# A change to a kernel

A Trainium2 kernel in raw Bass for eight cores. Each change is traced through the code before it is run; then its result is given, and at the end why.

## The inputs

From the reference program:

~~~python
kernel_name = 'mk_decoder_preln_d2_seqx_r4_1bd807'
~~~

The reference program's inputs, by name, type and shape, before any split over the cores:

~~~text
x: float32 [8, 256, 256]
ctx_1024: float32 [8, 77, 256]
mask_1x1xSxS2_fk1: float32 [1, 1, 256, 77]
L0_attn_w_qkv: float32 [768, 256]
L0_attn_b_qkv: float32 [768]
L0_attn_qn_w: float32 [16]
L0_attn_kn_w: float32 [16]
L0_attn_w_proj: float32 [256, 256]
L0_attn_b_proj: float32 [256]
L0_xattn_Wq: float32 [256, 256]
L0_xattn_Wk: float32 [256, 256]
L0_xattn_Wv: float32 [256, 256]
L0_xattn_gq: float32 [16]
L0_xattn_bq: float32 [16]
L0_xattn_gk: float32 [16]
L0_xattn_bk: float32 [16]
L0_xattn_Wo: float32 [256, 256]
L0_xattn_bo: float32 [256]
L0_ffn_centroids: float32 [16, 256]
L0_ffn_expert_biases: float32 [16]
L0_ffn_Wr: float32 [16, 256, 256]
L0_ffn_br: float32 [16, 256]
L0_ffn_Ws: float32 [2, 256, 256]
L0_ffn_bs: float32 [2, 256]
L1_attn_Wq: float32 [256, 256]
L1_attn_bq: float32 [256]
L1_attn_Wk: float32 [256, 256]
L1_attn_bk: float32 [256]
L1_attn_Wv: float32 [256, 256]
L1_attn_bv: float32 [256]
L1_attn_Wo: float32 [256, 256]
L1_attn_bo: float32 [256]
L1_attn_head_mask: float32 [16]
L1_xattn_wq_w: float32 [256, 256]
L1_xattn_wq_b: float32 [256]
L1_xattn_wk_w: float32 [256, 256]
L1_xattn_wk_b: float32 [256]
L1_xattn_wv_w: float32 [256, 256]
L1_xattn_wv_b: float32 [256]
L1_xattn_dense_w: float32 [256, 256]
L1_xattn_dense_b: float32 [256]
L1_ffn_sim_matrix: float32 [256, 8]
L1_ffn_gates: float32 [8]
L1_ffn_q_proj: float32 [8, 256, 128]
L1_ffn_k_proj: float32 [8, 256, 128]
L1_ffn_v_proj: float32 [8, 256, 128]
L1_ffn_o_proj: float32 [8, 128, 256]
~~~

## The kernel

This version passes the check below. Parts that the changes do not touch are left out, as marked.

~~~python
import numpy as np
from contextlib import ExitStack
import concourse.bass as bass
from concourse import mybir
fp32 = mybir.dt.float32
fp32r = mybir.dt.float32r
bf16 = mybir.dt.bfloat16
ALU = mybir.AluOpType
ACT = mybir.ActivationFunctionType
AX = mybir.AxisListType
CORES = 8
S, C = 256, 256
SK = 77
H, DH = 16, 16
P = 128
T = S // P
CT = C // P
HG = 4
G = H // HG
# ... lines 20 to 22 left out
N_ROUTED, N_ATTN = 16, 8
TILES_OF = (slice(0, 1), slice(1, 3))
NORM_EPS = 1e-12
ROW = 4 * C
# ... lines 27 to 32 left out
def wait_apart(engine):
    engine.nop(nofuse=True)
class Layer:
    def __init__(self, sync, gpsimd, tensor, scalar, vector):
        self.sync, self.gpsimd, self.tensor, self.scalar, self.vector = sync, gpsimd, tensor, scalar, vector
def tile(t):
    return slice(t * P, (t + 1) * P)
def heads(g):
    return slice(g * HG, (g + 1) * HG)
class Norm:
    def __init__(self, nc, shared, layer, scaled=False):
        self.nc, self.shared, self.scaled = nc, shared, scaled
        self.tiles = T * layer
        self.xc, self.xc_t, self.rstd = shared.xc, shared.xc_t, shared.rstd
    def moments(self, dve, t):
        nc, shared, n = self.nc, self.shared, self.tiles + t + 1
# ... lines 49 to 54 left out
        nc, shared = self.nc, self.shared
# ... lines 56 to 61 left out
    def scale(self, pool):
        nc, shared = self.nc, self.shared
        for t in range(T):
            n = self.tiles + t + 1
            pool.wait_ge(shared.moments_done, n)
            nc.gpsimd.tensor_scalar(shared.var_eps[:, t:t + 1], shared.mean_var[:, t, 1:2], LN_EPS, None, ALU.add).then_inc(shared.var_eps_done, 1)
            pool.wait_ge(shared.var_eps_done, n)
            nc.gpsimd.tensor_tensor(shared.rstd[:, t:t + 1], shared.var_eps[:, t:t + 1], shared.neg_half[:, 0:1], ALU.pow).then_inc(shared.rstd_done, 1)
            pool.wait_ge(shared.rstd_done, n)
    def scale_quickly(self, act, t):
        nc, shared, n = self.nc, self.shared, self.tiles + t + 1
# ... lines 73 to 84 left out
    def wait_transposed(self, engine, t):
        engine.wait_ge(self.shared.xc_t_done, self.tiles + t + 1)
    def wait_scaled(self, engine, t):
        engine.wait_ge(self.shared.rstd_done, self.tiles + t + 1)
# ... lines 89 to 98 left out
BEFORE_IN_PLACE = {6: 2, 7: 3, 10: 4, 11: 6, 8: 7, 9: 10, 14: 11, 15: 8, 12: 9, 13: 14}
PLACE_OF_SCORES = tuple(f"s{n % 3}" for n in range(12)) + ("s0", "m0", "m1", "m2")
# ... lines 101 to 107 stand in the diff
        def sb(n, shape, dt=fp32):
            return ctx.enter_context(nc.sbuf_tensor(f"{name}_{n}", shape, dt))
        def ps(n, shape, dt=fp32):
            return ctx.enter_context(nc.psum_tensor(f"{name}_{n}", shape, dt))
        def signal(n):
            shared.signals.append(nc.alloc_semaphore(f"{name}_{n}"))
            return shared.signals[-1]
        xn_t, rstd = norm.xc_t, norm.rstd
# ... lines 116 to 145 left out
        attn_bank = [weighed_bank[:, 0, :], weighed_bank[:, 0, :], weighed_bank[:, 0, :], place["s1"][:, 0, :]]
# ... lines 147 to 174 left out
        if normed:
            sq_done = signal("sq_done")
# ... lines 177 to 186 left out
        def gpsimd(pool):
# ... lines 188 to 196 left out
            if normed:
                wait_late(pool)
                nc.gpsimd.tensor_tensor(key_gain[:, :], gains[:, 0:2], gains[:, 2:3].broadcast_to([P, 2]), ALU.mult).then_inc(key_gain_done, 1)
# ... lines 200 to 202 left out
            if not normed:
                wait_values(pool)
                pool.wait_ge(v_copied, 1)
# ... lines 206 to 211 stand in the diff
                for c in range(CT):
                    last = nc.tensor.matmul(qk_bank[t][:, :, :].rearrange("p a s -> p (a s)"), xn_t[:, c, tile(t)],
                                            wqkv[:, c, 0:2 * C], start=(c == 0), stop=(c == CT - 1))
                last.then_inc(qk_in_psum, 1)
            def transpose_qk(t):
                pe.wait_ge(qk_scaled, t + 1)
                for m in range(CT):
                    for which, bank, in_psum in ((1, k_t_bank[m], k_t_in_psum), (0, q_t_bank[m], q_t_in_psum)):
                        nc.tensor.transpose(bank[:, tile(t)], qk[:, t, which, tile(m)], shared.ident[:, :]).then_inc(in_psum, 1)
            def project_features(m, which):
                bank, in_psum = ((q_t_bank[m], q_t_in_psum), (k_t_bank[m], k_t_in_psum))[which]
# ... lines 223 to 385 left out
        def scalar(act):
            def square(t):
                act.wait_ge(qk_done, t + 1)
                nc.scalar.activation(qk_sq[:, t, :], qk[:, t].rearrange("p a c -> p (a c)"), ACT.Square).then_inc(sq_done, 1)
# ... lines 390 to 467 left out
            reciprocal(2)
# ... lines 469 to 474 stand in the diff
                norm.wait_scaled(dve, t)
                nc.vector.scalar_tensor_tensor(qk[:, t], qk_bank[t][:, :, :], rstd[:, t:t + 1], biases[:, 0:2 * C].rearrange("p (a c) -> p a c", a=2),
                                               ALU.mult, ALU.add).then_inc(qk_done, 1)
            def mean_squares(t):
                dve.wait_ge(sq_done, t + 1)
# ... lines 480 to 503 left out
            def max_parts(g):
# ... lines 505 to 507 left out
                high, low = (max_columns[:, g, :, :, n] for n in range(2))
# ... lines 509 to 547 left out
            maximum(15)
            denominator(0)
# ... lines 550 to 558 stand in the diff
            divide(3)
            finish_layer(nc, dve, x, out_bank, out_in_psum, x_done, following)
        return Layer(sync, gpsimd, tensor, scalar, vector)
def finish_layer(nc, dve, x, out_bank, out_in_psum, x_done, following):
    for t in range(T):
        dve.wait_ge(out_in_psum, t + 1)
        nc.vector.tensor_tensor(x[:, t, :], out_bank[t], x[:, t, :], ALU.add).then_inc(x_done, 1)
# ... lines 566 to 572 left out
class NormedContextKeys:
    def __init__(self, nc, shared, name, wkv, wq, wait, wait_wq, gain, offset):
        self.wait, self.wait_wq = wait, wait_wq
        self.nc, self.shared, self.wkv, self.wq, self.gain, self.offset = nc, shared, wkv, wq, gain, offset
        self.k_t, self.v = shared.ctx_k_t, shared.ctx_v
        self.in_psum, self.copied, self.worked, self.normed, self.k_t_in_psum, self.k_t_done = (
            nc.alloc_semaphore(f"{name}_{n}") for n in
            ("kv_in_psum", "kv_copied", "kv_worked", "k_normed", "k_t_in_psum", "ctx_k_t_done"))
# ... lines 581 to 589 left out
        ops, shared = self.nc.gpsimd, self.shared
# ... lines 591 to 624 left out
        wq = self.wq[:, :, :].rearrange("p c (h d) -> p (c h) d", d=DH)
# ... lines 626 to 643 left out
class ContextKeys:
    def __init__(self, nc, shared, name, wkv, wait, columns, values_bias):
        self.nc, self.shared, self.wkv, self.wait, self.columns, self.values_bias = nc, shared, wkv, wait, columns, values_bias
        self.k_t, self.v = shared.next_ctx_k_t, shared.next_ctx_v
        self.ones_done, self.in_psum, self.copied = (nc.alloc_semaphore(f"{name}_{n}") for n in ("ctx_ones_done", "kv_in_psum", "kv_copied"))
# ... lines 649 to 651 left out
    def project(self, pe, bank):
# ... lines 653 to 659 left out
        self.nc.tensor.matmul(bank[0:SK, C:2 * C], self.shared.ones[0:1, 0:SK], self.values_bias, start=False, stop=True).then_inc(self.in_psum, 1)
    def copy(self, dve, bank):
        dve.wait_ge(self.in_psum, 1)
        for m in range(CT):
            for e in range(2):
                self.nc.vector.tensor_scalar(self.k_t[:, e, m, :], bank[:, m * SK:(m + 1) * SK], self.shared.parity[:, e:e + 1],
                                             self.columns[:, m, 1 + e:2 + e], ALU.mult, ALU.add).then_inc(self.copied, 1)
        dve.wait_ge(self.ones_done, 1)
# ... lines 668 to 674 stand in the diff
    k_t, v = keys.k_t, keys.v
    with ExitStack() as ctx:
        def sb(n, shape, dt=fp32):
            return ctx.enter_context(nc.sbuf_tensor(f"{name}_{n}", shape, dt))
        def ps(n, shape, dt=fp32):
            return ctx.enter_context(nc.psum_tensor(f"{name}_{n}", shape, dt))
        def signal(n):
            shared.signals.append(nc.alloc_semaphore(f"{name}_{n}"))
            return shared.signals[-1]
        xn_t, rstd = norm.xc_t, norm.rstd
# ... lines 685 to 711 left out
        attn_bank = [pair_bank[0][:, 0, 0:S], pair_bank[0][:, 1, 0:S], tile_bank[0][:, 0:S], tile_bank[1][:, 0:S]] if masked else [b[:, 0:S] for b in 2 * q_bank]
# ... lines 713 to 731 left out
        else:
            sq_done = signal("sq_done")
# ... lines 734 to 738 left out
        def shift(engine, g):
            flat = "p t h s -> p (t h) s"
            return engine.tensor_tensor(shifted[:, g].rearrange(flat), masked_scores[:, g].rearrange(flat),
                                        neg_max[:, g].rearrange("p t h -> p (t h)").unsqueeze(2).broadcast_to([P, T * HG, SK]), ALU.add)
        def sync(sp):
# ... lines 744 to 749 stand in the diff
                pool.wait_ge(shifted_done, G - 1)
                router.unit_columns(pool)
# ... lines 752 to 883 left out
        def scalar(act):
            def square(t):
                act.wait_ge(q_in_psum, t + 1)
                norm.wait_scaled(act, t)
                nc.scalar.activation(q_sq[:, t, :], q_bank[t][:, 0:C], ACT.Square, scale=rstd[:, t:t + 1]).then_inc(sq_done, 1)
# ... lines 889 to 902 left out
            def reciprocals(n, first, last):
# ... lines 904 to 906 left out
                nc.scalar.activation(den[:, first:last], log_den[:, first:last], ACT.Exp, scale=-1.0).then_inc(recip_done, 1)
            if masked:
                router.square(act)
                for t in range(T):
                    norm.scale_quickly(act, t)
# ... lines 912 to 917 stand in the diff
                exponentials(2)
                exponentials(3)
                reciprocals(2, 1, 3)
                reciprocals(3, 3, 4)
            else:
                w_split.wait(act)
# ... lines 924 to 999 left out
BANKS = 4
EARLY_PAIRS = 2
ADDED_AT = 10
class ExpertWeights:
    def __init__(self, nc, weights, high, low, wait):
        self.nc, self.weights, self.high, self.low, self.wait = nc, weights, high, low, wait
        self.high_done = nc.alloc_semaphore("f0_w_high_done")
        self.low_done = nc.alloc_semaphore("f0_w_low_done")
    def round_high(self, act, pair):
        self.nc.scalar.activation(self.high[pair], self.weights[pair], ACT.Copy).then_inc(self.high_done, 1)
    def take_low(self, pool, pair):
        pool.wait_ge(self.high_done, pair + 1)
        self.nc.gpsimd.tensor_tensor(self.low[pair], self.weights[pair], self.high[pair].bitcast(fp32), ALU.subtract).then_inc(self.low_done, 1)
        pool.wait_ge(self.low_done, pair + 1)
def shared_and_routed_experts(nc, shared, name, norm, following, wait_weights, wait_shared, w_split, centroids, bias, ws, wb, at_end):
# ... lines 1015 to 1017 left out
    with ExitStack() as ctx:
        def sb(n, shape, dt=fp32):
            return ctx.enter_context(nc.sbuf_tensor(f"{name}_{n}", shape, dt))
        def ps(n, shape, dt=fp32):
            return ctx.enter_context(nc.psum_tensor(f"{name}_{n}", shape, dt))
        def signal(n):
            shared.signals.append(nc.alloc_semaphore(f"{name}_{n}"))
            return shared.signals[-1]
        xc, u_t, rstd = norm.xc, norm.xc_t, norm.rstd
        u_high = sb("u_high", [P, CT, S], fp32r)
        u_low = sb("u_low", [P, CT, S], fp32r)
        w_high, w_low = w_split.high, w_split.low
        for pair in range(EARLY_PAIRS, PAIRS):
            w_high.append(sb(f"w_high{pair}", [P, CT, 2 * C], fp32r)[:, :, :])
            w_low.append(sb(f"w_low{pair}", [P, CT, 2 * C], fp32r)[:, :, :])
        logits = sb("logits", [P, T, N_ROUTED])
# ... lines 1034 to 1038 left out
        top = sb("top", [P, T, 8])
        best_two = sb("best_two", [P, T, 8])
        others = sb("others", [P, T, N_ROUTED + 6])
# ... lines 1042 to 1046 left out
        u_t_bank = [expert_bank[BANKS - T + t][:, 0:C].rearrange("p (c s) -> p c s", c=CT) for t in range(T)]
# ... lines 1048 to 1052 left out
        u_high_done = signal("u_high_done")
        u_low_done = signal("u_low_done")
# ... lines 1055 to 1061 left out
        best_two_done = signal("best_two_done")
        others_done = signal("others_done")
# ... lines 1064 to 1162 left out
        def vector(dve):
            def take_u_low(t):
                dve.wait_ge(u_high_done, t + 1)
                nc.vector.tensor_tensor(u_low[:, :, tile(t)], u_t_bank[t], u_high[:, :, tile(t)].bitcast(fp32), ALU.subtract)\
                    .then_inc(u_low_done, 1)
# ... lines 1168 to 1231 left out
            for n in range(USES):
# ... lines 1233 to 1238 left out
                if n >= USES - T:
                    dve.wait_ge(pair_added, n + 1)
                    following.moments(dve, n - USES + T)
            for t in range(T):
# ... lines 1243 to 1248 stand in the diff
        self.sq_done, self.in_psum, self.floor_done, self.norm_done, self.sim_done, self.gate_done = (
            nc.alloc_semaphore(f"router_{n}") for n in ("sq_done", "in_psum", "floor_done", "norm_done", "sim_done", "gate_done"))
    def square(self, act):
        self.wait(act)
        self.nc.scalar.activation(self.shared.sim_sq[:, :, :], self.sim[:, :, :], ACT.Square).then_inc(self.sq_done, 1)
        self.nc.scalar.activation(self.gate[:, :], self.gate[:, :], ACT.Exp, scale=-1.0).then_inc(self.gate_done, 1)
    def norms(self, pe):
# ... lines 1256 to 1268 left out
    def unit_columns(self, pool):
        pool.wait_ge(self.floor_done, 1)
        self.nc.gpsimd.tensor_tensor(self.shared.sim_norm[:, :], self.shared.sim_norm[:, :], self.shared.neg_half[:, 0:N_ATTN], ALU.pow)\
            .then_inc(self.norm_done, 1)
        pool.wait_ge(self.norm_done, 1)
# ... lines 1274 to 1280 stand in the diff
        def sb(n, shape, dt=fp32):
            return ctx.enter_context(nc.sbuf_tensor(f"{name}_{n}", shape, dt))
        def ps(n, shape, dt=fp32):
            return ctx.enter_context(nc.psum_tensor(f"{name}_{n}", shape, dt))
        def signal(n):
# ... lines 1286 to 1305 stand in the diff
        gated_used = sb("gated_used", [P, T, N_ATTN])
        masked_logits = sb("masked_logits", [P, T, N_ATTN])
# ... lines 1308 to 1311 left out
        weights = sb("weights", [P, T, N_ATTN])
# ... lines 1313 to 1321 left out
        attn_t = sb("attn_t", [P, S])
        acc = sb("acc", [P, T, C])
        ring = [ps(f"ring{n}", [P, 4 * P]) for n in range(RING)]
        qk_t_bank = ps("qk_t_bank", [P, 2, S])
        route_bank = ps("route_bank", [P, 4, P])
# ... lines 1327 to 1345 stand in the diff
        fallback_done = signal("fallback_done")
        experts_done = signal("experts_done")
# ... lines 1348 to 1356 left out
        ring_used = signal("ring_used")
# ... lines 1358 to 1372 left out
        def sync(sp):
            for t in range(T):
                sp.wait_ge(ring_used, PROJECTED + PAIRS * (t + 1))
# ... lines 1376 to 1392 stand in the diff
                norm.wait_transposed(pe, T - 1)
                pe.wait_ge(router.sim_done, 1)
                for t in range(T):
                    for c in range(CT):
                        last = nc.tensor.matmul(logits_bank[:, t, :], u_t[:, c, tile(t)], sim[:, c, :], start=(c == 0), stop=(c == CT - 1))
# ... lines 1398 to 1409 stand in the diff
                if t == 1:
                    pe.wait_ge(qk_t_done, 1)
# ... lines 1412 to 1430 left out
            def weigh(t):
# ... lines 1432 to 1434 left out
                for k in range(t + 1):
                    last = nc.tensor.matmul(attn_bank[:, 0, tile(t)], qkv[:, k, 2, :], exps_t[:, TILES_OF[t].start + k, :],
                                            start=(k == 0), stop=(k == t))
                last.then_inc(attn_in_psum, 1)
# ... lines 1439 to 1446 stand in the diff
                norm.transpose(pe, u_t_bank[t], t)
# ... lines 1448 to 1454 stand in the diff
            project(1, 1)
            attend(0)
# ... lines 1457 to 1470 left out
            transpose_exps(1)
            weigh(1)
# ... lines 1473 to 1481 stand in the diff
                    nc.scalar.activation(route_exps[:, t, :], masked_logits[:, t, :], ACT.Exp, bias=neg_top[:, t:t + 1],
                                         accum_out=route_total[:, t:t + 1]).then_inc(route_exps_done, 1)
            def copy_qk_t(t):
                act.wait_ge(qk_t_in_psum, t + 1)
                nc.scalar.activation(qk_t[:, :, tile(t)], qk_t_bank[:, :, tile(t)], ACT.Copy).then_inc(qk_t_done, 1)
            def exponentials(t):
                act.wait_ge(max_done, t + 1)
                nc.scalar.activation(exps[:, TILES_OF[t], :], scores[:, TILES_OF[t], :], ACT.Exp, bias=neg_max[:, t:t + 1],
                                     accum_out=total[:, t:t + 1]).then_inc(exps_done, 1)
            def copy_exps_t(t):
                act.wait_ge(exps_t_in_psum, t + 1)
                nc.scalar.activation(exps_t[:, TILES_OF[t], :], exps_t_bank[:, TILES_OF[t], :], ACT.Copy).then_inc(exps_t_done, 1)
            def copy_attn(t):
# ... lines 1495 to 1503 stand in the diff
                exponentials(t)
# ... lines 1505 to 1510 stand in the diff
                dve.wait_ge(logit_scale_done, 1)
                for t in range(T):
                    nc.vector.scalar_tensor_tensor(logits[:, t, 0:N_ATTN], logits_bank[:, t, :], logit_scale[:, t:t + 1],
# ... lines 1514 to 1546 stand in the diff
                dve.wait_ge(absent_done, 1)
                dve.wait_ge(gated_used_done, 1)
                nc.vector.tensor_tensor(masked_logits[:, :, :], absent[:, :, :], gated_used[:, :, :], ALU.add).then_inc(masked_logits_done, 1)
                dve.wait_ge(masked_logits_done, 1)
                nc.vector.tensor_reduce(neg_top[:, :], masked_logits[:, :, :], AX.X, ALU.max, negate=True).then_inc(neg_top_done, 1)
            def route_weights():
# ... lines 1553 to 1555 left out
                for t in range(T):
                    nc.vector.scalar_tensor_tensor(weights[:, t, :], route_exps[:, t, :], route_recip[:, t:t + 1], experts[:, t, :],
                                                   ALU.mult, ALU.mult).then_inc(weights_done, 1)
            def add_projected(t, i):
                use = t * N_ATTN + i
                dve.wait_ge(ring_filled, use + 1)
# ... lines 1562 to 1571 stand in the diff
                dve.wait_ge(scores_in_psum, t + 1)
                wait_constants(dve)
# ... lines 1574 to 1576 left out
                nc.vector.tensor_reduce(neg_max[:, t:t + 1], scores[:, tiles, :], AX.XY, ALU.max, negate=True).then_inc(max_done, 1)
            def weights_of_outputs(t):
# ... lines 1579 to 1581 left out
                dve.wait_ge(weights_done, T)
                nc.vector.tensor_scalar(out_weights[:, t, :], weights[:, t, :], recip[:, t:t + 1], None, ALU.mult).then_inc(out_weights_done, 1)
# ... lines 1584 to 1590 stand in the diff
                        dve.wait_ge(first_added, t * PAIRS + pair + 1)
                    elif pair >= 1:
                        dve.wait_ge(ring_used, use)
                    src = x[:, t, :] if pair == 0 and k == 0 else acc[:, t, :]
# ... lines 1595 to 1600 stand in the diff
            route_logits()
            add_projected(1, 0)
# ... lines 1603 to 1617 left out
def decoder(nc, w, out):
    with ExitStack() as ctx:
        def sb(n, shape, dt=fp32):
            return ctx.enter_context(nc.sbuf_tensor(n, shape, dt))
        class Shared:
            pass
        shared = Shared()
        shared.signals = []
        shared.x = sb("x_res", [P, T, C])
        shared.sim_sq = sb("sim_sq", [P, CT, N_ATTN])
        shared.sim_norm = sb("sim_norm", [P, N_ATTN])
        shared.stats = sb("stats", [P, T, 6])
        shared.mean_var = sb("mean_var", [P, T, 2])
        shared.var_eps = sb("var_eps", [P, T])
        shared.rstd = sb("rstd", [P, T])
        shared.xc = sb("xc", [P, T, C])
        shared.xc_t = sb("xc_t", [P, CT, S])
        shared.ident = sb("ident", [P, P])
        shared.ident_bf = sb("ident_bf", [P, P], bf16)
        shared.ones = sb("ones", [P, P])
        shared.neg_half = sb("neg_half", [P, T * H])
        shared.rms_eps = sb("rms_eps", [P, 1])
        shared.ln_eps = sb("ln_eps", [P, 1])
        shared.bias_row = shared.ident[:, DH:DH + 1]
        shared.ctx_t = sb("ctx_t", [P, CT, SK])
        shared.ctx_kv = sb("ctx_kv", [P, 2 * C])
        shared.ctx_work = sb("ctx_work", [P, C])
        shared.ctx_halves = sb("ctx_halves", [P, CT * H, DH // 2])
        shared.ctx_sums = sb("ctx_sums", [P, H])
        shared.wq_sums = sb("wq_sums", [P, CT * H])
        shared.ctx_k_t = sb("ctx_k_t", [P, 2, CT, SK])
        shared.ctx_v = sb("ctx_v", [SK, H, 2 * DH])
        shared.next_ctx_k_t = sb("next_ctx_k_t", [P, 2, CT, SK])
# ... lines 1651 to 1668 stand in the diff
                  mask=sb("x1_mask", [P, T, SK]))
        size = 3 * CT * N_ATTN * P
# ... lines 1671 to 1676 stand in the diff
            "row": [(row[0:1, :], w["row"])],
            "columns": [(columns[:, :], w["columns"])],
# ... lines 1679 to 1709 left out
        shared.stats_done = nc.alloc_semaphore("stats_done")
        shared.moments_done = nc.alloc_semaphore("moments_done")
        shared.var_eps_done = nc.alloc_semaphore("var_eps_done")
        shared.rstd_done = nc.alloc_semaphore("rstd_done")
        shared.xc_done = nc.alloc_semaphore("xc_done")
        shared.xc_t_in_psum = nc.alloc_semaphore("xc_t_in_psum")
        shared.xc_t_done = nc.alloc_semaphore("xc_t_done")
# ... lines 1717 to 1724 left out
        causal_done = nc.alloc_semaphore("causal_done")
        masks_done = nc.alloc_semaphore("masks_done")
        stored = nc.alloc_semaphore("stored")
        def start_loads(sp, *layers):
            for layer in layers:
                for dst, src in loads[layer]:
                    sp.dma_start(dst, src).then_inc(loaded[layer], 16)
        def wait_loaded(layer):
            return lambda engine: engine.wait_ge(loaded[layer], 16 * len(loads[layer]))
# ... lines 1734 to 1736 left out
        shared.keep_warm = keep_warm
# ... lines 1738 to 1805 left out
            nc.gpsimd.tensor_tensor(a1["wo"][:, :, :], a1["wo"][:, :, :], head_mask[:, :].unsqueeze(2).broadcast_to([P, G, C]), ALU.mult)\
                .then_inc(masks_done, 1)
            nc.gpsimd.tensor_scalar(x1["mask"][:, :, :], x1["mask"][:, :, :], -1e9, None, ALU.mult).then_inc(masks_done, 1)
# ... lines 1809 to 1818 left out
        keys1 = ContextKeys(nc, shared, "x1", x1["wkv"], wait_next, of_x1, row[0:1, 3 * C:4 * C])
        router = Router(nc, shared, f1["sim"], f1["gate"], wait_loaded("rest"), lambda pe: pe.wait_ge(causal_done, 3))
        def wait_row(engine):
            engine.wait_ge(row_done, 2)
        norms = [Norm(nc, shared, n, scaled=n in (3, 4)) for n in range(6)]
# ... lines 1824 to 1853 left out
        def wait_all(sp):
            sp.wait_ge(stored, 16 * T)
            for layer in loads:
                wait_loaded(layer)(sp)
        def wait_late(engine):
            wait_loaded("a0_late")(engine)
# ... lines 1860 to 1868 stand in the diff
                prepare_shared_weights(pool)
                for pair in range(EARLY_PAIRS):
                    w_split.take_low(pool, pair)
            first = [
                self_attention(nc, shared, "a0", norms[0], norms[1], keys=keys0, opening=Opening, wait_weights=wait_loaded("a0"), wait_late=wait_late,
                               wait_row=wait_row, wait_values=wait_loaded("a0_values"), wait_copied=wait_copied, **a0),
                cross_attention(nc, shared, "x0", norms[1], norms[2], keys0, x0["wq"], x0["wo"], wait_loaded("x0_late"), columns[:, 5:7],
                                at_end=at_end, w_split=w_split, next_keys=keys1, wait_weights=keys0.wait_queries),
                shared_and_routed_experts(nc, shared, "f0", norms[2], norms[3], wait_loaded("f0"), wait_shared_weights, w_split,
                                          f0["centroids"], f0["bias"], f0["ws"], f0["wb"], at_end=prepare_later_layers),
            ]
# ... lines 1880 to 1891 stand in the diff
    f = {k: np.asarray(v) for k, v in inputs.items()}
    def rows(weights):
# ... lines 1894 to 1918 left out
    columns = np.concatenate([
# ... lines 1920 to 1965 left out
~~~

## The check

Each version is built for the chip and then run in the instruction-level simulator with its race detector on. The run must end, and the outputs must be finite and agree with the reference within bounds. A version can fail by a data race, a semaphore race, a deadlock, NaN or inf, wrong values, a read of memory that it has not written, or a refusal by the build. The simulator fills memory that was never written with NaN and refuses most reads of bytes that still belong to an earlier tile.

## Change 1, to the kernel above

~~~diff
--- before.py
+++ after.py
@@ -101,7 +101,7 @@
 def maxima_until(n):
     return MAXIMA_ORDER.index(n) + 1
 def self_attention(nc, shared, name, norm, following, wqkv, wo, wait_weights, wait_late, wait_values, columns=None, values_bias=None, biases=None,
-                   gains=None, wait_row=None, keys=None, opening=None, start_others=None, wait_copied=None):
+                   gains=None, wait_row=None, keys=None, opening=None, start_others=None, wait_copied=None, w_split=None):
     x = shared.x
     normed = gains is not None
     with ExitStack() as ctx:
@@ -206,6 +206,8 @@
                 nc.gpsimd.tensor_tensor(v[:, :, :, 0:DH], v[:, :, :, 0:DH],
                                         values_bias.rearrange("p (h d) -> p h d", d=DH).unsqueeze(1).broadcast_to([P, T, H, DH]), ALU.add).then_inc(v_done, 1)
                 pool.wait_ge(v_done, 1)
+                for i in range(BY_VECTOR + BY_SCALAR):
+                    w_split.take_low(pool, i)
         def tensor(pe):
             def project_tokens(t):
                 norm.wait_transposed(pe, t)
@@ -469,6 +471,9 @@
             reciprocal(3)
             if keys:
                 keys.copy_keys(act, keys_bank)
+            if not normed:
+                for i in range(BY_VECTOR, BY_VECTOR + BY_SCALAR):
+                    w_split.round_by_scalar(act, i)
         def vector(dve):
             def projected(t):
                 dve.wait_ge(qk_in_psum, t + 1)
@@ -550,9 +555,16 @@
             maximum(12)
             maximum(13)
             max_parts(3)
+            if not normed:
+                w_split.round_by_vector(dve, 0)
             divide(0)
             denominator(1)
+            if not normed:
+                w_split.round_by_vector(dve, 1)
             divide(1)
+            if not normed:
+                for i in range(2, BY_VECTOR):
+                    w_split.round_by_vector(dve, i)
             denominator(2)
             divide(2)
             denominator(3)
@@ -668,7 +680,7 @@
         self.nc.vector.tensor_copy(self.v[:, :, 0:DH], bank[0:SK, C:2 * C].rearrange("p (h d) -> p h d", d=DH)).then_inc(self.copied, 1)
     def wait_keys(self, pe):
         pe.wait_ge(self.copied, 2 * CT + 1)
-def cross_attention(nc, shared, name, norm, following, keys, wq, wo, wait_late, columns, mask=None, at_start=None, at_end=None, w_split=None, router=None,
+def cross_attention(nc, shared, name, norm, following, keys, wq, wo, wait_late, columns, mask=None, at_start=None, at_end=None, w_split=None, router=None, attention_weights=None,
                     next_keys=None, wait_weights=None):
     x = shared.x
     masked = mask is not None
@@ -744,6 +756,8 @@
             pass
         def gpsimd(pool):
             if masked:
+                for i in range(BY_VECTOR + BY_SCALAR, N_ATTN):
+                    attention_weights.take_low(pool, i)
                 for g in range(G - 1):
                     pool.wait_ge(max_done, g + 1)
                     shift(nc.gpsimd, g).then_inc(shifted_done, 1)
@@ -912,6 +926,8 @@
                 for t in range(T):
                     norm.transposed(act, xn_bank[t], t)
                 copy_q(0)
+                for i in range(BY_VECTOR + BY_SCALAR, N_ATTN):
+                    attention_weights.round_by_scalar(act, i)
                 exponentials(0)
                 exponentials(1)
                 reciprocals(1, 0, 1)
@@ -1243,6 +1259,36 @@
                 following.centre(dve, t)
         return Layer(sync, gpsimd, tensor, scalar, vector)
 RING = 4
+IN_FRONT = 7
+BY_VECTOR = 5
+BY_SCALAR = 2
+class AttentionWeights:
+    def __init__(self, nc, weights, high, low, wait):
+        self.nc, self.weights, self.high, self.low, self.wait = nc, weights, high, low, wait
+        self.high_by_vector = nc.alloc_semaphore("f1_w_high_by_vector")
+        self.high_by_scalar = nc.alloc_semaphore("f1_w_high_by_scalar")
+        self.low_done = nc.alloc_semaphore("f1_w_low_done")
+    def round_by_vector(self, dve, i):
+        if i == 0:
+            self.wait(dve)
+        self.nc.vector.tensor_copy(self.high[:, :, i], self.weights[:, :, i]).then_inc(self.high_by_vector, 1)
+    def round_by_scalar(self, act, i):
+        if i == BY_VECTOR:
+            self.wait(act)
+        self.nc.scalar.activation(self.high[:, :, i], self.weights[:, :, i], ACT.Copy).then_inc(self.high_by_scalar, 1)
+    def take_low(self, pool, i):
+        if i < BY_VECTOR:
+            pool.wait_ge(self.high_by_vector, i + 1)
+        else:
+            pool.wait_ge(self.high_by_scalar, i - BY_VECTOR + 1)
+        self.nc.gpsimd.tensor_tensor(self.low[:, :, i], self.weights[:, :, i], self.high[:, :, i].bitcast(fp32), ALU.subtract).then_inc(self.low_done, 1)
+        pool.wait_ge(self.low_done, i + 1)
+    def wait_parts(self, pe, i):
+        if i < BY_VECTOR:
+            pe.wait_ge(self.high_by_vector, i + 1)
+        else:
+            pe.wait_ge(self.high_by_scalar, i - BY_VECTOR + 1)
+        pe.wait_ge(self.low_done, i + 1)
 class Router:
     def __init__(self, nc, shared, sim, gate, wait, wait_ones):
         self.nc, self.shared, self.sim, self.gate, self.wait, self.wait_ones = nc, shared, sim, gate, wait, wait_ones
@@ -1274,7 +1320,7 @@
         self.nc.gpsimd.tensor_tensor(self.sim[:, :, :], self.sim[:, :, :], self.shared.sim_norm[:, :].unsqueeze(1).broadcast_to([P, CT, N_ATTN]),
                                      ALU.mult).then_inc(self.sim_done, 1)
         pool.wait_ge(self.sim_done, 1)
-def attention_of_experts(nc, shared, name, norm, router, wqkv, wo, causal, store, wait_weights, wait_constants):
+def attention_of_experts(nc, shared, name, norm, router, w_split, wo, causal, store, wait_weights, wait_constants):
     x = shared.x
     sim, gate = router.sim, router.gate
     with ExitStack() as ctx:
@@ -1286,20 +1332,19 @@
             shared.signals.append(nc.alloc_semaphore(f"{name}_{n}"))
             return shared.signals[-1]
         xc, u_t, rstd = norm.xc, norm.xc_t, norm.rstd
-        un_sq = sb("un_sq", [P, T, C])
+        u_high = sb("u_high", [P, CT, S], fp32r)
+        u_low = sb("u_low", [P, CT, S], fp32r)
+        var_rstd = sb("var_rstd", [P, T])
         norm_sq = sb("norm_sq", [P, T])
         norm_sq_eps = sb("norm_sq_eps", [P, T])
         norm_recip = sb("norm_recip", [P, T])
         logit_scale = sb("logit_scale", [P, T])
         scaled_experts = sb("scaled_experts", [P, T, N_ATTN])
-        logits = sb("logits", [P, T, N_ATTN + 6])
-        active = sb("active", [P, T, N_ATTN])
-        n_active = sb("n_active", [P, T])
-        inactive = sb("inactive", [P, T])
+        logits = sb("logits", [P, T, N_ATTN + 7])
+        fallback = sb("fallback", [P, T, 1])
         top = sb("top", [P, T, 8])
         best_two = sb("best_two", [P, T, 8])
-        others = sb("others", [P, T, N_ATTN + 6])
-        fallback = sb("fallback", [P, T, N_ATTN])
+        others = sb("others", [P, T, N_ATTN + 7])
         experts = sb("experts", [P, T, N_ATTN])
         gated = sb("gated", [P, T, N_ATTN])
         absent = sb("absent", [P, T, N_ATTN])
@@ -1327,19 +1372,27 @@
         scores_bank = ps("scores_bank", [P, 4, P])
         attn_bank = ps("attn_bank", [P, 2, S])
         logits_bank = route_bank[:, 0, 0:T * N_ATTN].rearrange("p (t e) -> p t e", t=T)
+        in_front = [ring[0][:, :], ring[1][:, :], qk_t_bank[:, :, :].rearrange("p a s -> p (a s)"), scores_bank[:, :, :].rearrange("p a k -> p (a k)"),
+                    attn_bank[:, :, :].rearrange("p a s -> p (a s)"), ring[2][:, :], ring[3][:, :]]
+        used_again = {IN_FRONT: 0, IN_FRONT + 1: 1, IN_FRONT + 2: 5, IN_FRONT + 3: 6}
+        def bank_of(use):
+            return in_front[use] if use < IN_FRONT else ring[(use - IN_FRONT) % RING][:, :]
+        def wait_bank(pe, use):
+            if use >= IN_FRONT:
+                pe.wait_ge(ring_used, used_again.get(use, use - RING) + 1)
         u_t_bank = [ring[RING - T + t][:, 0:C].rearrange("p (c s) -> p c s", c=CT) for t in range(T)]
         exps_t_bank = route_bank[:, 0:3, :]
         constants_done = signal("constants_done")
-        sq_done = signal("sq_done")
+        u_high_done = signal("u_high_done")
+        u_low_done = signal("u_low_done")
+        var_rstd_done = signal("var_rstd_done")
+        norm_sq_done = signal("norm_sq_done")
         norm_eps_done = signal("norm_eps_done")
         norm_done = signal("norm_done")
         logit_scale_done = signal("logit_scale_done")
         scaled_experts_done = signal("scaled_experts_done")
         logits_in_psum = signal("logits_in_psum")
         logits_done = signal("logits_done")
-        active_done = signal("active_done")
-        n_active_done = signal("n_active_done")
-        inactive_done = signal("inactive_done")
         top_done = signal("top_done")
         best_two_done = signal("best_two_done")
         others_done = signal("others_done")
@@ -1376,17 +1429,20 @@
                 store(sp, t)
         def gpsimd(pool):
             def token_norms():
-                pool.wait_ge(sq_done, T)
-                wait_apart(pool)
-                nc.gpsimd.tensor_scalar(norm_sq_eps[:, :], norm_sq[:, :], NORM_EPS ** 2, None, ALU.max).then_inc(norm_eps_done, 1)
+                norm.wait_scaled(pool, T - 1)
+                nc.gpsimd.tensor_tensor(var_rstd[:, :], shared.mean_var[:, :, 1], rstd[:, :], ALU.mult).then_inc(var_rstd_done, 1)
+                pool.wait_ge(var_rstd_done, 1)
+                nc.gpsimd.tensor_tensor(norm_sq[:, :], var_rstd[:, :], rstd[:, :], ALU.mult).then_inc(norm_sq_done, 1)
+                pool.wait_ge(norm_sq_done, 1)
+                nc.gpsimd.tensor_scalar(norm_sq_eps[:, :], norm_sq[:, :], float(C), NORM_EPS ** 2, ALU.mult, ALU.max).then_inc(norm_eps_done, 1)
                 pool.wait_ge(norm_eps_done, 1)
                 nc.gpsimd.tensor_tensor(norm_recip[:, :], norm_sq_eps[:, :], shared.neg_half[:, 0:T], ALU.pow).then_inc(norm_done, 1)
                 pool.wait_ge(norm_done, 1)
                 nc.gpsimd.tensor_tensor(logit_scale[:, :], norm_recip[:, :], rstd[:, :], ALU.mult).then_inc(logit_scale_done, 1)
-            norm.scale(pool)
             nc.gpsimd.memset(logits[:, :, N_ATTN:], -4.0).then_inc(constants_done, 1)
             pool.wait_ge(constants_done, 1)
             nc.gpsimd.memset(best_two[:, :, 2:8], -4.0).then_inc(constants_done, 1)
+            norm.scale(pool)
             token_norms()
         def tensor(pe):
             def route():
@@ -1398,12 +1454,19 @@
                 last.then_inc(logits_in_psum, 1)
             def project(t, i):
                 use = t * N_ATTN + i
-                bank = ring[use % RING][:, 0:3 * P]
-                if use >= RING:
-                    pe.wait_ge(ring_used, use - RING + 1)
-                norm.wait_transposed(pe, T - 1 if use >= RING - T else t)
-                for c in range(CT):
-                    last = nc.tensor.matmul(bank, u_t[:, c, tile(t)], wqkv[:, c, i, :, :].rearrange("p n d -> p (n d)"), start=(c == 0), stop=(c == CT - 1))
+                bank = bank_of(use)[:, 0:3 * P]
+                wait_bank(pe, use)
+                if use >= IN_FRONT - T:
+                    norm.wait_transposed(pe, T - 1)
+                    pe.wait_ge(u_low_done, T)
+                pe.wait_ge(u_high_done, t + 1)
+                pe.wait_ge(u_low_done, t + 1)
+                w_split.wait_parts(pe, i)
+                products = ((u_high, w_split.high), (u_low, w_split.high), (u_high, w_split.low))
+                for k, (u_part, w_part) in enumerate(products):
+                    for c in range(CT):
+                        last = nc.tensor.matmul(bank, u_part[:, c, tile(t)], w_part[:, c, i, :, :].rearrange("p n d -> p (n d)"),
+                                                start=(k == 0 and c == 0), stop=(k == len(products) - 1 and c == CT - 1))
                 last.then_inc(ring_filled, 1)
             def transpose_qk(t):
                 pe.wait_ge(ring_used, N_ATTN * (t + 1))
@@ -1439,8 +1502,8 @@
             def output(t, pair):
                 use = PROJECTED + t * PAIRS + pair
                 pe.wait_ge(attn_done, t + 1)
-                pe.wait_ge(ring_used, use - RING + 1)
-                nc.tensor.matmul(ring[use % RING][:, :], attn_t[:, tile(t)], wo[:, 2 * pair:2 * pair + 2, :].rearrange("p a c -> p (a c)"),
+                wait_bank(pe, use)
+                nc.tensor.matmul(bank_of(use), attn_t[:, tile(t)], wo[:, 2 * pair:2 * pair + 2, :].rearrange("p a c -> p (a c)"),
                                  start=True, stop=True).then_inc(ring_filled, 1)
             shared.keep_warm(ring[0][:, 0:S], f"{name}_norm")
             for t in range(T):
@@ -1448,7 +1511,7 @@
             wait_weights(pe)
             for i in range(N_ATTN):
                 project(0, i)
-                if i == RING - T - 1:
+                if i == 0:
                     route()
             project(1, 0)
             transpose_qk(0)
@@ -1473,9 +1536,8 @@
             for pair in range(PAIRS):
                 output(1, pair)
         def scalar(act):
-            def square(t):
-                norm.wait_scaled(act, t)
-                nc.scalar.activation(un_sq[:, t, :], xc[:, t, :], ACT.Square, scale=rstd[:, t:t + 1], accum_out=norm_sq[:, t:t + 1]).then_inc(sq_done, 1)
+            def round_u(t):
+                nc.scalar.activation(u_high[:, :, tile(t)], u_t_bank[t], ACT.Copy).then_inc(u_high_done, 1)
             def exponentials_of_routes():
                 act.wait_ge(neg_top_done, 1)
                 for t in range(T):
@@ -1495,9 +1557,9 @@
                 act.wait_ge(attn_in_psum, t + 1)
                 nc.scalar.activation(attn_t[:, tile(t)], attn_bank[:, 0, tile(t)], ACT.Copy).then_inc(attn_done, 1)
             norm.transposed(act, u_t_bank[0], 0)
+            round_u(0)
             norm.transposed(act, u_t_bank[1], 1)
-            square(0)
-            square(1)
+            round_u(1)
             exponentials_of_routes()
             for t in range(T):
                 copy_qk_t(t)
@@ -1505,6 +1567,9 @@
                 copy_exps_t(t)
                 copy_attn(t)
         def vector(dve):
+            def take_u_low(t):
+                dve.wait_ge(u_high_done, t + 1)
+                nc.vector.tensor_tensor(u_low[:, :, tile(t)], u_t_bank[t], u_high[:, :, tile(t)].bitcast(fp32), ALU.subtract).then_inc(u_low_done, 1)
             def choose():
                 dve.wait_ge(logits_in_psum, 1)
                 dve.wait_ge(router.gate_done, 3)
@@ -1514,33 +1579,26 @@
                                                    gate[:, :], ALU.mult, ALU.subtract).then_inc(logits_done, 1)
                 dve.wait_ge(logits_done, T)
                 dve.wait_ge(constants_done, 2)
-                real = logits[:, :, 0:N_ATTN]
-                nc.vector.tensor_scalar(active[:, :, :], real, 0.0, None, ALU.is_gt).then_inc(active_done, 1)
                 for t in range(T):
                     nc.vector.max(top[:, t, :], logits[:, t, :]).then_inc(top_done, 1)
-                dve.wait_ge(active_done, 1)
-                nc.vector.tensor_reduce(n_active[:, :], active[:, :, :], AX.X, ALU.add).then_inc(n_active_done, 1)
                 dve.wait_ge(top_done, T)
-                nc.vector.tensor_copy(best_two[:, :, 0:2], top[:, :, 0:2]).then_inc(best_two_done, 1)
-                dve.wait_ge(n_active_done, 1)
-                nc.vector.tensor_scalar(inactive[:, :], n_active[:, :], 0.0, None, ALU.is_equal).then_inc(inactive_done, 1)
-                dve.wait_ge(best_two_done, 1)
+                nc.vector.tensor_scalar(fallback[:, :, :], top[:, :, 0:1], 0.0, 8.0, ALU.is_le, ALU.mult).then_inc(fallback_done, 1)
+                nc.vector.tensor_copy(best_two[:, :, 0:1], top[:, :, 0:1]).then_inc(best_two_done, 1)
+                dve.wait_ge(fallback_done, 1)
+                nc.vector.scalar_tensor_tensor(best_two[:, :, 1:2], fallback[:, :, :], -4.0, top[:, :, 1:2], ALU.add, ALU.min).then_inc(best_two_done, 1)
+                dve.wait_ge(best_two_done, 2)
                 wait_apart(dve)
                 for t in range(T):
                     nc.vector.match_replace(others[:, t, :], best_two[:, t, :], logits[:, t, :], 4.0).then_inc(others_done, 1)
-                dve.wait_ge(others_done, T)
-                nc.vector.tensor_tensor(fallback[:, :, :], others[:, :, 0:N_ATTN], real, ALU.not_equal).then_inc(fallback_done, 1)
-                dve.wait_ge(fallback_done, 1)
-                dve.wait_ge(inactive_done, 1)
-                for t in range(T):
-                    nc.vector.scalar_tensor_tensor(experts[:, t, :], fallback[:, t, :], inactive[:, t:t + 1], active[:, t, :],
-                                                   ALU.mult, ALU.add).then_inc(experts_done, 1)
-                for t in range(T):
-                    dve.wait_ge(experts_done, t + 1)
-                    nc.vector.tensor_scalar(scaled_experts[:, t, :], experts[:, t, :], rstd[:, t:t + 1], None, ALU.mult).then_inc(scaled_experts_done, 1)
+                for t in range(T):
+                    dve.wait_ge(others_done, t + 1)
+                    nc.vector.tensor_scalar(scaled_experts[:, t, :], others[:, t, 0:N_ATTN], 0.0, rstd[:, t:t + 1], ALU.is_gt, ALU.mult)\
+                        .then_inc(scaled_experts_done, 1)
                 dve.wait_ge(scaled_experts_done, T)
             def route_logits():
+                nc.vector.tensor_scalar(experts[:, :, :], others[:, :, 0:N_ATTN], 0.0, None, ALU.is_gt).then_inc(experts_done, 1)
                 nc.vector.tensor_scalar(gated[:, :, :], logits[:, :, 0:N_ATTN], 0.0, None, ALU.max).then_inc(gated_done, 1)
+                dve.wait_ge(experts_done, 1)
                 nc.vector.tensor_scalar(absent[:, :, :], experts[:, :, :], 1.0, 1e9, ALU.subtract, ALU.mult).then_inc(absent_done, 1)
                 dve.wait_ge(gated_done, 1)
                 nc.vector.tensor_tensor(gated_used[:, :, :], gated[:, :, :], experts[:, :, :], ALU.mult).then_inc(gated_used_done, 1)
@@ -1562,10 +1620,10 @@
                 expert = scaled_experts[:, t, i:i + 1]
                 total_t = qkv[:, t].rearrange("p a d -> p (a d)")
                 if i == 0:
-                    nc.vector.tensor_scalar(total_t, ring[use % RING][:, 0:3 * P], expert, None, ALU.mult).then_inc(ring_used, 1)
+                    nc.vector.tensor_scalar(total_t, bank_of(use)[:, 0:3 * P], expert, None, ALU.mult).then_inc(ring_used, 1)
                 else:
                     dve.wait_ge(ring_used, use)
-                    nc.vector.scalar_tensor_tensor(total_t, ring[use % RING][:, 0:3 * P], expert, total_t, ALU.mult, ALU.add)\
+                    nc.vector.scalar_tensor_tensor(total_t, bank_of(use)[:, 0:3 * P], expert, total_t, ALU.mult, ALU.add)\
                         .then_inc(ring_used, 1)
             def maximum(t):
                 tiles = TILES_OF[t]
@@ -1584,7 +1642,7 @@
                 dve.wait_ge(out_weights_done, t + 1)
             def add_output(t, pair):
                 use = PROJECTED + t * PAIRS + pair
-                bank = ring[use % RING][:, :].rearrange("p (a c) -> p a c", a=2)
+                bank = bank_of(use).rearrange("p (a c) -> p a c", a=2)
                 dve.wait_ge(ring_filled, use + 1)
                 for k in range(2):
                     if k == 1:
@@ -1595,6 +1653,8 @@
                     dst = x[:, t, :] if pair == PAIRS - 1 and k == 1 else acc[:, t, :]
                     nc.vector.scalar_tensor_tensor(dst, bank[:, k, :], out_weights[:, t, 2 * pair + k:2 * pair + k + 1], src, ALU.mult, ALU.add)\
                         .then_inc((first_added, ring_used)[k], 1)
+            for t in range(T):
+                take_u_low(t)
             choose()
             for i in range(N_ATTN):
                 add_projected(0, i)
@@ -1651,18 +1711,13 @@
         shared.next_ctx_v = sb("next_ctx_v", [SK, H, 2 * DH])
         shared.selector = sb("selector", [P, P], bf16)
         warm = sb("warm", [P, S], bf16)
-        row = sb("row", [P, ROW])
-        biases = sb("biases", [P, 3 * C])
         columns = sb("columns", [P, COLUMNS])
         shared.parity = columns[:, 0:2]
         of_a1, of_x1 = (columns[:, 11 + n * 3 * CT:11 + (n + 1) * 3 * CT].rearrange("p (m n) -> p m n", m=CT) for n in range(2))
-        a0 = dict(wqkv=sb("a0_wqkv", [P, CT, 3 * C]), biases=biases, wo=sb("a0_wo", [P, G, C]), gains=columns[:, 2:5])
-        x0 = dict(wq=sb("x0_wq", [P, CT, C]), wkv=sb("x0_wkv", [P, CT, 2 * C]), wo=sb("x0_wo", [P, G, C]))
         experts = sb("experts", [P, CT * (N_ROUTED + 1) * C])
         f0 = dict(centroids=sb("f0_centroids", [P, CT, N_ROUTED]), bias=sb("f0_bias", [P, N_ROUTED]), wb=sb("f0_wb", [N_ROUTED + 2, C]),
                   wr=experts[:, 0:CT * N_ROUTED * C].rearrange("p (a e c) -> p a e c", a=CT, e=N_ROUTED),
                   ws=experts[:, CT * N_ROUTED * C:].rearrange("p (a c) -> p a c", a=CT))
-        ws_pair = sb("f0_ws_pair", [P, CT, 2, C])
         a1 = dict(wqkv=sb("a1_wqkv", [P, CT, 3 * C]), wo=sb("a1_wo", [P, G, C]), columns=of_a1, values_bias=sb("a1_values_bias", [P, C])[:, :])
         head_mask = sb("a1_head_mask", [P, G])
         x1 = dict(wq=sb("x1_wq", [P, CT, C]), wkv=sb("x1_wkv", [P, CT, 2 * C]), wo=sb("x1_wo", [P, G, C]),
@@ -1671,6 +1726,14 @@
         f1 = dict(sim=sb("f1_sim", [P, CT, N_ATTN]), gate=sb("f1_gate", [P, N_ATTN]), causal=sb("f1_causal", [P, 3, P]),
                   wqkv=experts[:, 0:size].rearrange("p (a e n d) -> p a e n d", a=CT, e=N_ATTN, n=3),
                   wo=experts[:, size:size + N_ATTN * C].rearrange("p (e c) -> p e c", e=N_ATTN))
+        first_half = ExitStack()
+        def of_first_half(n, shape, dt=fp32):
+            return first_half.enter_context(nc.sbuf_tensor(n, shape, dt))
+        row = of_first_half("row", [P, ROW])
+        biases = of_first_half("biases", [P, 3 * C])
+        a0 = dict(wqkv=of_first_half("a0_wqkv", [P, CT, 3 * C]), biases=biases, wo=of_first_half("a0_wo", [P, G, C]), gains=columns[:, 2:5])
+        x0 = dict(wq=of_first_half("x0_wq", [P, CT, C]), wkv=of_first_half("x0_wkv", [P, CT, 2 * C]), wo=of_first_half("x0_wo", [P, G, C]))
+        ws_pair = of_first_half("f0_ws_pair", [P, CT, 2, C])
         by_tile = "b (t p) c -> p (b t) c"
         loads = {
             "first": [(shared.x[:, :, :], w["x"].rearrange(by_tile, p=P))],
@@ -1860,9 +1923,9 @@
             wait_loaded("columns")(engine)
         def wait_copied(engine):
             engine.wait_ge(keys0.copied, 1)
-        with ExitStack() as split:
-            high = [split.enter_context(nc.sbuf_tensor(f"f0_w_high{n}", [P, CT, 2 * C], fp32r))[:, :, :] for n in range(EARLY_PAIRS)]
-            low = [split.enter_context(nc.sbuf_tensor(f"f0_w_low{n}", [P, CT, 2 * C], fp32r))[:, :, :] for n in range(EARLY_PAIRS)]
+        with first_half:
+            high = [of_first_half(f"f0_w_high{n}", [P, CT, 2 * C], fp32r)[:, :, :] for n in range(EARLY_PAIRS)]
+            low = [of_first_half(f"f0_w_low{n}", [P, CT, 2 * C], fp32r)[:, :, :] for n in range(EARLY_PAIRS)]
             pairs = [f0["wr"][:, :, 2 * n:2 * n + 2, :].rearrange("p a e c -> p a (e c)") for n in range(N_ROUTED // 2)]
             w_split = ExpertWeights(nc, pairs, high, low, wait_loaded("f0"))
             def at_end(pool):
@@ -1880,12 +1943,15 @@
         run(first)
         nc.clear_and_free_semaphores(shared.signals)
         nc.all_engine_barrier()
+        f1_w_high = sb("f1_w_high", [P, CT, N_ATTN, 3, P], fp32r)
+        f1_w_low = sb("f1_w_low", [P, CT, N_ATTN, 3, P], fp32r)
+        attention_weights = AttentionWeights(nc, f1["wqkv"], f1_w_high[:, :, :, :, :], f1_w_low[:, :, :, :, :], wait_loaded("f1"))
         run([
-            self_attention(nc, shared, "a1", norms[3], norms[4], start_others=lambda sp: start_loads(sp, "f1"),
+            self_attention(nc, shared, "a1", norms[3], norms[4], start_others=lambda sp: start_loads(sp, "f1"), w_split=attention_weights,
                            wait_weights=wait_loaded("rest"), wait_late=wait_masks, wait_values=wait_loaded("rest"), **a1),
-            cross_attention(nc, shared, "x1", norms[4], norms[5], keys1, x1["wq"], x1["wo"], wait_loaded("rest"), of_x1, mask=x1["mask"], router=router,
+            cross_attention(nc, shared, "x1", norms[4], norms[5], keys1, x1["wq"], x1["wo"], wait_loaded("rest"), of_x1, mask=x1["mask"], router=router, attention_weights=attention_weights,
                             wait_weights=wait_masks),
-            attention_of_experts(nc, shared, "f1", norms[5], router, f1["wqkv"], f1["wo"], f1["causal"], store,
+            attention_of_experts(nc, shared, "f1", norms[5], router, attention_weights, f1["wo"], f1["causal"], store,
                                  wait_loaded("f1"), wait_constants),
         ], wait_all)
 def laid_out(inputs):
~~~

### Trace

1. Hunks in order.
- `self_attention` gains `w_split`. Its Pool, when not normed, runs `take_low` for i = 0..6, its Activation queue rounds 5 and 6, and its Vector queue rounds 0..4 before and between its `divide` calls.
- `cross_attention` gains `attention_weights`. When masked, Pool takes low 7 and Activation rounds 7.
- `AttentionWeights` is new, with three semaphores.
- `attention_of_experts` drops `un_sq`, `active`, `n_active` and `inactive`. It adds `u_high`, `u_low`, `var_rstd`, a seven-bank front `in_front`, `bank_of` and `wait_bank`.
- Pool's token norms come from the variance, and the two memsets move in front of `norm.scale(pool)`.
- `project` makes three fp32r products, `route()` moves to i == 0, and `choose` is rewritten.
- `decoder` moves `row`, `biases`, `a0`, `x0` and `ws_pair` into `first_half`, and allocates `f1_w_high` and `f1_w_low` after the barrier.

2. Do the split counts agree? Vector rounds 0, 1, then `range(2, 5)`, giving `high_by_vector` 5. Activation rounds 5, 6, then 7, giving `high_by_scalar` 3. Pool's `take_low(4)` waits for vector 5, `take_low(5)` for scalar 5-5+1 = 1, and `take_low(7)` for scalar 3. `low_done` rises 1..8 on one queue, each with its own wait. `wait_parts(pe, 7)` asks scalar 3 and low 8. The counts close.

3. Can the splits deadlock? In a1 Pool parks after `pool.wait_ge(v_done, 1)`, so the values are already biased, and `take_low` is the last printed Pool work there. Vector's first rounding waits for "f1", which SP starts through `start_others`; the position of that call is left out. Pool's scalar waits end when Activation finishes a1. In x1, round 7 follows `copy_q(0)` and precedes `exponentials(0)`. Pool's first shift needs `max_done`, itself downstream of queries. Norm 4 is `scaled`, with the reciprocal root in `norm.scale_quickly(act, t)`, so x1's queries need no Pool. No cycle appears.

4. Are the new operands legal? `high[:, :, i]` is [P, 2, 3, 128], matching the weights' slice. Vector and Activation write fp32r SBUF, and Pool reads SBUF only. `u_t_bank` is PSUM, read by Activation and Vector only. The subtraction has one PSUM input and one SBUF input. Each matmul is 384 fp32 columns, within the 512 the Trainium skill allows one bank. `start` falls only on k = 0, c = 0 and `stop` on the sixth product. That is one accumulation group per bank.

5. Does the seven-bank front reuse banks safely? Uses 0..6 take ring0, ring1, `qk_t_bank`, `scores_bank`, `attn_bank`, ring2, ring3. Use 7 takes ring[0] and waits `ring_used` 1. Use 8 waits 2. Use 9 takes ring[2], last holding use 5, and waits 6. Use 10 waits 7. Use 11 takes ring[0] after use 7 and waits 8. Use 16 takes ring[(16-7)%4] = ring[1], last holding use 12, and waits 13. Use 23 takes ring[0] after 19 and waits 20. `transpose_qk(0)` waits `ring_used` 8, past uses 2, 3 and 4. Every reuse has its wait.

6. Uses 5 and 6 overwrite the transposed inputs in ring2 and ring3. The guard `use >= IN_FRONT - T` begins at 5, with `wait_transposed(pe, T - 1)` and `u_low_done` at T. Low tile t follows high tile t, so all three readers of each bank are done. Vector touches bank t only after `u_high_done` t+1, which keeps it off Activation's read. Is there a collision with x1's PSUM through the early use of three banks? PE issues both `norm.transpose` calls before any projection. The tile-1 transpose needs centred tile 1, which comes after `finish_layer` read the last output bank. That closes it.

7. Can `route()` starve? It follows use 0, needing `xc_t` and `sim_done`. Vector takes both u lows first, then enters `choose`, which waits `logits_in_psum`. PE issues `route()` before use 7, the first to wait on `ring_used`. No cycle.

8. Does the new choice select the same experts? The pads are seven values of -4. With top > 0, `fallback` is 0 and `best_two[1]` is min(-4, second) = -4; top and seven pads become 4, and `others > 0` equals the active set. With top ≤ 0, `fallback` is 8 and the entry is min(4, second) = second; the two best become 4, plus six pads. Columns 0:8 alone are read. `best_two_done` gets 2, matching its wait. `experts_done` now gets 1, and its printed wait asks 1. The waits in `route_weights` before its loop are left out.

9. Token norms: var × rstd × rstd × C is the sum of squares of `xc * rstd`, which the square accumulation gave. Pool waits each step, and `norm.wait_scaled(pool, T - 1)` covers rstd and the variance.

10. Does `first_half` free live memory? Its `with` ends before `run(first)`, but the layers' own stacks also close before their instructions run, so that is only address planning. The new parts are written after `nc.all_engine_barrier()`. `row[0:1, 3 * C:4 * C]` is read by `keys1`, passed as `next_keys` to x0 in the first run. Space: two parts of 24,576 B make 49,152 B. The moved group is 31,744 B, so the second half's base grows by 17,408 B. The first half already held 16,384 B of early pairs beside f0's six later pairs, 49,152 B. No exhaustion shows.

11. `u_high` and `u_low` alias x1's SBUF, since x1's stack closed before f1's opened. `round_u(0)` waits for PE's tile-0 transpose, which PE issues after x1's last output matmul, and matmuls finish in order. x1's act and Vector reads feed that matmul. Ordered.

12. The moved memsets are the sharp place. Formerly `norm.scale(pool)` waited `moments_done` for layer 5 before `nc.gpsimd.memset(logits[:, :, N_ATTN:], -4.0)`. Now Pool reaches it after x1's shifts for g = 0, 1, 2, `unit_columns` and `sim_done`, while x1's exponentials and weighing may still run. What of x1 lies there? In f1, 4096 B of u parts, five small tiles and `scaled_experts` precede `logits`, so the memset falls a little above byte 4200 and `best_two` soon after.

13. x1's allocation list is left out. Pool is already ordered after `masked_scores` of groups 0..2, which it read itself after `max_done` 1..3. Those groups are 3 × 2464 = 7392 B. If one or two 2048 B query tiles come first, bytes near 4200..4500 lie in group 0, and the memset is ordered. If `shifted` or exponentials lie there, it would race. The printed lines show no overlap with a live reader, so this remains a possibility and not a finding.

14. Weighing: no printed count, bank or operand fails. The riskiest new access is the early memset. It is closed only in part, by `pool.wait_ge(max_done, g + 1)` ahead of the shifts, because the address list is unseen. A data race there ranks first among possible faults; a left-out wait on `experts_done` ranks behind. The forecast is a pass, with moderate confidence.

Verdict before the run: it passes the check (chance of passing: 60 in 100).

### Result

The version failed with a data race.

~~~text
RaceCondition: Single-core race (core 0)
WRITE(f1_logits) without proper synchronization with prior op READ(x1_probs) which is PE instruction #697, but this WRITE is only synchronized with PE instructions through #661.
Prior Instruction I-1899 :  PE Matmult out=[dt.float32@x1_pair_bank0_set+65536:[[1024, 32], [1, 256]]] in=[dt.float32@x1_probs_set+512:[[4096, 77], [1, 256]], dt.float32@next_ctx_v_set+256:[[512, 77], [1, 32]]] start_tensor_calc=True stop_tensor_calc=True tile_size=(128, 32) tile_position=(0, 64) 
Current Instruction I-1502 :  PL Memset wait:S[router_sim_done]>=1 out=[dt.float32@f1_logits_set+8:[[30, 128], [15, 2], [1, 7]]] mode=Const constant=3229614080  update:S[f1_constants_done]++1
~~~

## Trying a fix

Steps 12 to 14 suspected this memset but left it a possibility. Pool's write of `f1_logits`, I-1502, reuses bytes of `x1_probs`, which PE matmul #697, I-1899, still reads. Its wait is `router_sim_done` >= 1, and Pool is ordered only after PE #661. The change moved `norm.scale(pool)`, whose first act is the wait on `moments_done`, behind both memsets. A repair by order must put Pool after the x1 weighing that reads these bytes. Layer 5's tile-0 moments follow `finish_layer`'s `out_in_psum` wait, hence that output matmul and the weighing it needs. The message counts elements: `logits` overlaps elements 512 to 767 of a 4096-element row, and `best_two`, a few hundred bytes on, lies there too. One wait before the first memset covers both and keeps the new order.

~~~diff
--- before.py
+++ after.py
@@ -1440,4 +1440,5 @@
                 pool.wait_ge(norm_done, 1)
                 nc.gpsimd.tensor_tensor(logit_scale[:, :], norm_recip[:, :], rstd[:, :], ALU.mult).then_inc(logit_scale_done, 1)
+            pool.wait_ge(shared.moments_done, norm.tiles + 1)
             nc.gpsimd.memset(logits[:, :, N_ATTN:], -4.0).then_inc(constants_done, 1)
             pool.wait_ge(constants_done, 1)
~~~

The wait asks `norm.tiles + 1`, the same count as the first wait of `norm.scale`, so it adds no dependency that Pool did not already meet and no deadlock. It orders both memsets after every read of `x1_probs`. The remaining risk is a second fault that this race hid, in the aliased `u_high` parts, the early banks or the rewritten choice; the trace found each of those ordered, so a pass is likely. Chance of passing: 83 in 100.

The patched version passed the check.

The run confirms that the added wait closes the reported race, on the simulator; the patched version was not run on a chip. It cures the fault and keeps both memsets in front of `norm.scale(pool)`, giving up their overlap with the end of x1. That layer 5's tile-0 moments follow `finish_layer`, and that tile 0's output needs all the weighing, rests on left-out lines. The place of `best_two` follows from the printed allocations, not from the message. A wait was also not the only possible repair: tiles that do not share bytes with `x1_probs` would need no such order.

## Why change 1 failed

The rule is the message's: a write by one engine needs synchronization with every earlier reader of its bytes on another engine. Before the change, the wait inside `norm.scale(pool)` protected both memsets. The Trainium skill's TensorE page says matmuls start and complete in program order, so a wait that follows x1's output matmul also covers the weighing issued before it.

A chip would be exposed too: the engines are independent and unsynchronized, and -4.0 could enter x1's probabilities. Whether the timing on a chip lets it happen was not tested.

The trace in hindsight. Step 13 went wrong, after step 12 had found the place and the lost wait. It closed with "The printed lines show no overlap with a live reader", guessing that one or two query tiles and then `masked_scores` lie near those bytes. An unproved layout was treated as safety. The printed code gave the better test: x1's `ExitStack` closes before f1's opens, so any x1 tile may lie under `logits`, and Pool's remaining printed waits were those of `take_low`, the shifts and the router, none of which is seen to follow the last of x1's weighing. The line that raises `floor_done` is left out; the message settles it, since Pool was ordered only through PE #661. The missing `moments_done` wait does not prove an overlap, but it was reason enough not to forecast a pass until the layout was shown to be clear.

Step 14 then called the memset "closed only in part" by `max_done` and still forecast a pass. Step 10's sums recount correctly: 49,152 less 31,744 is 17,408. The second fault that step 14 ranked, a wait on `experts_done`, did not show: the patched version keeps those lines and passes.

To carry over. When a write to a layer's own tile is moved ahead of the wait that ended the previous layer, and the layers share SBUF by closed stacks, list which engines' last reads and writes the remaining waits cover; do not count on a guessed layout.
